# A change to a kernel

A Trainium2 kernel in Tile for eight cores. Each change is traced through the code before it is run; then its result is given, and at the end why.

## The inputs

From the reference program:

~~~python
kernel_name = 'mk_adj_resnorm_d4_adj_r2_7f3ae9'
~~~

The reference program's inputs, by name, type and shape, before any split over the cores:

~~~text
x: bfloat16 [8, 1500, 64]
adj: bfloat16 [8, 1500, 1500]
L0_gnn_kernel: bfloat16 [4, 64, 16]
L0_gnn_attention_kernel: bfloat16 [4, 64, 16]
L0_gnn_attention_kernel_2: bfloat16 [4, 64, 16]
L0_gnn_bias: bfloat16 [1, 1, 4, 16]
L2_gnn_weight: bfloat16 [64, 64]
L2_gnn_bias: bfloat16 [64]
~~~

## The kernel

This version passes the check below.

~~~python
import numpy as np
import concourse.bass as bass
import concourse.tile as tile
from concourse import mybir
from concourse.kernels.custom_comms.mesh import tile_mesh_allgather_device
F32 = mybir.dt.float32
BF16 = mybir.dt.bfloat16
F16 = mybir.dt.float16
ALU = mybir.AluOpType
ACT = mybir.ActivationFunctionType
AX = mybir.AxisListType
ET = mybir.EngineType
P = 128
T = 12
N = 1500
J0 = [min(P * t, N - P) for t in range(T)]
DUP = P * T - N
C = 3
TC = T // C
CO = [0, 512, 1024]
CW = [512, 512, N - 1024]
NP = 1536
H = 4
D = 16
F = 64
BIG = 2048.0
EPS = 1e-5
GROUPS = [list(range(8))]
ACT_EVERY = 7
AHEAD = 4
NX = 1488
def input_shard_spec():
    m = ("core_a", "core_b", "hbm")
    return {"x": (m, None, None), "adj": (m, None, None)}
def kernel(tc, ins, outs):
    nc = tc.nc
    x_in, a_in, out = ins["x"], ins["adj"], outs[0]
    ident_np = np.eye(P, dtype=np.float32)
    ident_d = nc.inline_tensor(ident_np, name="ident_c")
    with tc.sbuf_pool(name="const", bufs=1) as cp, tc.sbuf_pool(name="big", bufs=1) as bp:
        xb = cp.tile([P, T, F], BF16, name="xb")
        nc.sync.dma_start(out=xb[:, 0:TC], in_=x_in[0][0:TC * P].rearrange("(t p) f -> p t f", p=P))
        idf = cp.tile([P, P], F32, name="idf")
        nc.scalar.dma_start(out=idf[:], in_=ident_d[:, :])
        kst = cp.tile([F, 3, H, D], BF16, name="kst")
        for i, nm in enumerate(("L0_gnn_attention_kernel", "L0_gnn_attention_kernel_2", "L0_gnn_kernel")):
            nc.scalar.dma_start(out=kst[:, i], in_=ins[nm].rearrange("h f d -> f h d"))
        epst = cp.tile([P, 1], F32, name="epst")
        nc.vector.memset(epst[:], EPS)
        dummy = cp.tile([P, 1], F32, name="dummy")
        nc.scalar.activation(out=dummy[:], in_=epst[:], func=ACT.Exp)
        nc.scalar.dma_start(out=xb[:, TC:T - 1], in_=x_in[0][TC * P:(T - 1) * P].rearrange("(t p) f -> p t f", p=P))
        nc.scalar.dma_start(out=xb[:, T - 1], in_=x_in[0][N - P:N])
        at, mt = [], []
        for u in range(T):
            at.append(bp.tile([P, NP], BF16, name=f"at{u}"))
            mt.append(bp.tile([P, N], F16, name=f"mt{u}"))
            nc.sync.dma_start_transpose(out=at[u][:, 0:NX], in_=a_in[0][0:NX, J0[u]:J0[u] + P])
        tl = cp.tile([P, T, 16], BF16, name="tl")
        nc.sync.dma_start_transpose(out=tl[:, 0:T - 1, :], in_=a_in[0][N - 16:N, 0:(T - 1) * P])
        nc.sync.dma_start_transpose(out=tl[:, T - 1, :], in_=a_in[0][N - 16:N, N - P:N])
        bias0 = cp.tile([P, F], BF16, name="bias0")
        nc.sync.dma_start(out=bias0[:], in_=ins["L0_gnn_bias"].rearrange("a b h d -> (a b) (h d)").broadcast_to([P, F]))
        ww = cp.tile([128, F], BF16, name="ww")
        nc.sync.dma_start(out=ww[0:64], in_=ins["L2_gnn_weight"][:, :])
        nc.sync.dma_start(out=ww[64:128], in_=ins["L2_gnn_weight"][:, :])
        bias2 = cp.tile([P, F], BF16, name="bias2")
        nc.sync.dma_start(out=bias2[:], in_=ins["L2_gnn_bias"].rearrange("(a f) -> a f", a=1).broadcast_to([P, F]))
        kz = cp.tile([F, H + 1, P], BF16, name="kz")
        nc.vector.memset(kz[:], 0.0)
        fs = cp.tile([P, H, N], F16, name="fs")
        fo = cp.tile([P, N], F16, name="fo")
        ft = cp.tile([P, T, H, D + 1], F16, name="ft")
        xt = cp.tile([F, N], BF16, name="xt")
        idb = cp.tile([P, P], BF16, name="idb")
        nc.vector.tensor_copy(out=idb[:], in_=idf[:])
        id4 = cp.tile([P, P], F16, name="id4")
        for h in range(H):
            nc.gpsimd.tensor_copy(out=kz[:, h, 32 * h:32 * h + D], in_=kst[:, 0, h])
        nc.vector.tensor_copy(out=kz[:, H].rearrange("f (h d) -> f h d", h=H)[:, :, 0:D], in_=kst[:, 1])
        nc.vector.tensor_scalar(out=id4[:], in0=idf[:], scalar1=4.0, scalar2=None, op0=ALU.mult)
        mhalf = cp.tile([P, TC], F32, name="mhalf")
        nc.gpsimd.memset(mhalf[:], -0.5)
        nc.gpsimd.memset(ft[:, :, :, D:D + 1], 1.0)
        x0f = cp.tile([P, T, F], F32, name="x0f")
        x0h = cp.tile([P, T, F + 1], F16, name="x0h")
        def undup(tile_ap):
            nc.gpsimd.memset(tile_ap[0:DUP], 0.0)
        def bc(ap, n):
            return ap.unsqueeze(2).to_broadcast([P, n, F])
        def layernorm(pool, y, n, o16, o32, tag, light=False):
            ve = nc.gpsimd if light else nc.vector
            s1 = pool.tile([P, n], F32, name="s1" + tag)
            nc.vector.reduce_sum(out=s1[:], in_=y, axis=AX.X)
            sq = pool.tile([P, n, F], F32, name="sq" + tag)
            if light:
                nc.gpsimd.tensor_tensor(out=sq[:], in0=y, in1=y, op=ALU.mult)
            else:
                nc.scalar.activation(out=sq[:], in_=y, func=ACT.Square)
            s2 = pool.tile([P, n], F32, name="s2" + tag)
            nc.vector.reduce_sum(out=s2[:], in_=sq[:], axis=AX.X)
            nm = pool.tile([P, n], F32, name="nm" + tag)
            ve.tensor_scalar(out=nm[:], in0=s1[:], scalar1=-1.0 / F, scalar2=0.0, op0=ALU.mult, op1=ALU.add)
            v = pool.tile([P, n], F32, name="v" + tag)
            ve.tensor_tensor(out=v[:], in0=s1[:], in1=nm[:], op=ALU.mult)
            ve.tensor_tensor(out=v[:], in0=v[:], in1=s2[:], op=ALU.add)
            rs = pool.tile([P, n], F32, name="rs" + tag)
            if light:
                nc.gpsimd.tensor_scalar(out=v[:], in0=v[:], scalar1=1.0 / F, scalar2=EPS, op0=ALU.mult, op1=ALU.add)
                nc.gpsimd.tensor_tensor(out=rs[:], in0=v[:], in1=mhalf[:, 0:n], op=ALU.pow)
            else:
                nc.scalar.activation(out=rs[:], in_=v[:], func=ACT.Sqrt, scale=1.0 / F, bias=epst[0:P])
                nc.vector.reciprocal(out=rs[:], in_=rs[:])
            yc = pool.tile([P, n, F], F32, name="yc" + tag)
            nc.gpsimd.tensor_tensor(out=yc[:], in0=y, in1=bc(nm[:], n), op=ALU.add)
            ve.tensor_tensor(out=o16, in0=yc[:], in1=bc(rs[:], n), op=ALU.mult)
            if o32 is not None:
                nc.gpsimd.tensor_tensor(out=o32, in0=yc[:], in1=bc(rs[:], n), op=ALU.mult)
        with tc.psum_pool(name="pm", bufs=1) as pm, tc.psum_pool(name="ps", bufs=7) as psp, \
                tc.sbuf_pool(name="wk", bufs=5) as wk, tc.sbuf_pool(name="we", bufs=10) as we, tc.sbuf_pool(name="lnp", bufs=2) as lnp:
            tmp = {}
            def xpose(c):
                tp = psp.tile([F, TC, P], BF16, name="sc")
                tmp["x", c] = tp
                for k in range(TC):
                    nc.tensor.transpose(tp[:, k, :], xb[:, TC * c + k], idb[:])
            def xpose_out(c):
                tp = tmp["x", c]
                w = CW[c] // P * P
                nc.vector.tensor_copy(out=xt[:, CO[c]:CO[c] + w], in_=tp[:].rearrange("f k p -> f (k p)")[:, 0:w])
                if w < CW[c]:
                    nc.vector.tensor_copy(out=xt[:, CO[c] + w:CO[c] + CW[c]], in_=tp[:, TC - 1, P - (CW[c] - w):P])
            def project(c, i):
                pp = psp.tile([P, 512], F32, name="sc")
                tmp["p", c, i] = pp
                nc.tensor.matmul(pp[:, 0:CW[c]], lhsT=kz[:, i], rhs=xt[:, CO[c]:CO[c] + CW[c]], start=True, stop=True)
            def project_out(c, i, act):
                pp = tmp["p", c, i]
                cs = slice(CO[c], CO[c] + CW[c])
                dst = fo[:, cs] if i == H else fs[:, i, cs]
                if act:
                    nc.scalar.copy(out=dst, in_=pp[:, 0:CW[c]])
                else:
                    nc.vector.tensor_copy(out=dst, in_=pp[:, 0:CW[c]])
            def feats(c):
                pp = psp.tile([P, TC, H, D], F32, name="sc")
                tmp["f", c] = pp
                for k in range(TC):
                    u = TC * c + k
                    nc.tensor.matmul(pp[:, k].rearrange("p h d -> p (h d)"), lhsT=xt[:, J0[u]:J0[u] + P], rhs=kst[:, 2].rearrange("f h d -> f (h d)"), start=True, stop=True)
            def feats_out(c):
                nc.vector.tensor_copy(out=ft[:, TC * c:TC * c + TC, :, 0:D], in_=tmp["f", c][:])
                if c == C - 1:
                    undup(ft[:, T - 1])
            def masks(c, u):
                cs = slice(CO[c], CO[c] + CW[c])
                if c == C - 1:
                    nc.gpsimd.tensor_copy(out=at[u][:, NX:N], in_=tl[:, u, 16 - (N - NX):16])
                nc.gpsimd.tensor_scalar(out=mt[u][:, cs], in0=at[u][:, cs], scalar1=BIG, scalar2=-BIG, op0=ALU.mult, op1=ALU.add)
            units = [(c, u, h) for c in range(C) for u in range(T) for h in range(H)]
            NU = len(units)
            UPC = NU // C
            sct, rt, et, accs = {}, {}, {}, {}
            def on_act(q):
                return q % ACT_EVERY == ACT_EVERY - 1
            def score(q):
                c, u, h = units[q]
                sc = psp.tile([P, 512], F32, name="sc")
                sct[q] = sc
                nc.tensor.matmul(sc[:, 0:CW[c]], lhsT=fo[:, J0[u]:J0[u] + P], rhs=fs[:, h, CO[c]:CO[c] + CW[c]], start=True, stop=False, skip_group_check=True)
            def lrelu(q):
                c, u, h = units[q]
                r = wk.tile([P, 512], F16, name="r")
                rt[q] = r
                if on_act(q):
                    nc.scalar.activation(out=r[:, 0:CW[c]], in_=sct[q][:, 0:CW[c]], func=ACT.Relu)
                else:
                    nc.vector.scalar_tensor_tensor(out=r[:, 0:CW[c]], in0=sct[q][:, 0:CW[c]], scalar=0.0, in1=mt[u][:, CO[c]:CO[c] + CW[c]], op0=ALU.max, op1=ALU.add)
            def expo(q):
                c, u, h = units[q]
                sc = sct[q]
                w = CW[c]
                nc.tensor.matmul(sc[:, 0:w], lhsT=id4[:], rhs=rt[q][:, 0:w], start=False, stop=True, skip_group_check=True)
                e = we.tile([P, 512], BF16, name="e")
                if on_act(q):
                    e0 = wk.tile([P, 512], BF16, name="e0")
                    nc.scalar.activation(out=e0[:, 0:w], in_=sc[:, 0:w], func=ACT.Exp, scale=0.05)
                    nc.gpsimd.tensor_tensor(out=e[:, 0:w], in0=e0[:, 0:w], in1=at[u][:, CO[c]:CO[c] + w], op=ALU.mult)
                else:
                    nc.scalar.activation(out=e[:, 0:w], in_=sc[:, 0:w], func=ACT.Exp, scale=0.05)
                et[q] = e
            def attend(q):
                c, u, h = units[q]
                first = c not in accs
                if first:
                    accs[c] = pm.tile([P, TC, H, D + 1], F32, name="acc")
                for k in range(TC):
                    o = J0[TC * c + k] - CO[c]
                    nc.tensor.matmul(accs[c][:, k, h, :], lhsT=et[q][:, o:o + P], rhs=ft[:, u, h, :], start=(first and k == 0), stop=(u == T - 1), skip_group_check=True)
            def evac(c):
                a = lnp.tile([P, TC, H, D + 1], F32, name="a")
                tmp["a", c] = a
                nc.scalar.copy(out=a[:], in_=accs[c][:])
            def finish_last():
                c = C - 1
                a = tmp["a", c]
                nc.scalar.activation(out=dummy[:], in_=a[:, 0, 0, 0:1], func=ACT.Sqrt, scale=0.0, bias=epst[0:P])
                den = lnp.tile([P, TC, H], F32, name="den")
                dv = a[:, :, :, D:D + 1].rearrange("p k h o -> p k (h o)")
                nc.vector.scalar_tensor_tensor(out=den[:], in0=dv, scalar=0.0, in1=dv, op0=ALU.is_equal, op1=ALU.add)
                nc.vector.reciprocal(out=den[:], in_=den[:])
                y = lnp.tile([P, TC, H, D], F32, name="y0")
                nc.vector.tensor_tensor(out=y[:], in0=a[:, :, :, 0:D], in1=den[:].unsqueeze(3).to_broadcast([P, TC, H, D]), op=ALU.mult)
                y3 = y[:].rearrange("p k h d -> p k (h d)")
                xs = slice(c * TC, (c + 1) * TC)
                nc.vector.tensor_tensor(out=y3, in0=y3, in1=bias0[:].unsqueeze(1).to_broadcast([P, TC, F]), op=ALU.add)
                nc.vector.scalar_tensor_tensor(out=y3, in0=y3, scalar=0.0, in1=xb[:, xs, :], op0=ALU.max, op1=ALU.add)
                layernorm(lnp, y3, TC, x0h[:, xs, 0:F], x0f[:, xs, :], "a")
                nc.gpsimd.memset(x0h[:, xs, F:F + 1], 1.0)
                undup(x0h[:, T - 1])
            def finish_steps(c):
                xs = slice(c * TC, (c + 1) * TC)
                a = tmp["a", c]
                den = lnp.tile([P, TC, H], F32, name="den")
                dv = a[:, :, :, D:D + 1].rearrange("p k h o -> p k (h o)")
                y = lnp.tile([P, TC, H, D], F32, name="y0")
                y3 = y[:].rearrange("p k h d -> p k (h d)")
                sq = lnp.tile([P, TC, F], F32, name="sqa")
                yc = lnp.tile([P, TC, F], F32, name="yca")
                s1, s2, nm, v, rs = [lnp.tile([P, TC], F32, name=nn) for nn in ("s1a", "s2a", "nma", "va", "rsa")]
                po, ve = nc.gpsimd, nc.vector
                return [
                    (1, lambda: ve.scalar_tensor_tensor(out=den[:], in0=dv, scalar=0.0, in1=dv, op0=ALU.is_equal, op1=ALU.add)),
                    (1, lambda: ve.reciprocal(out=den[:], in_=den[:])),
                    (2, lambda: po.tensor_tensor(out=y[:], in0=a[:, :, :, 0:D], in1=den[:].unsqueeze(3).to_broadcast([P, TC, H, D]), op=ALU.mult)),
                    (3, lambda: po.tensor_tensor(out=y3, in0=y3, in1=bias0[:].unsqueeze(1).to_broadcast([P, TC, F]), op=ALU.add)),
                    (7, lambda: ve.scalar_tensor_tensor(out=y3, in0=y3, scalar=0.0, in1=xb[:, xs, :], op0=ALU.max, op1=ALU.add)),
                    (8, lambda: ve.reduce_sum(out=s1[:], in_=y3, axis=AX.X)),
                    (8, lambda: po.tensor_tensor(out=sq[:], in0=y3, in1=y3, op=ALU.mult)),
                    (9, lambda: po.tensor_scalar(out=nm[:], in0=s1[:], scalar1=-1.0 / F, scalar2=0.0, op0=ALU.mult, op1=ALU.add)),
                    (9, lambda: po.tensor_tensor(out=v[:], in0=s1[:], in1=nm[:], op=ALU.mult)),
                    (10, lambda: po.tensor_tensor(out=yc[:], in0=y3, in1=bc(nm[:], TC), op=ALU.add)),
                    (12, lambda: ve.reduce_sum(out=s2[:], in_=sq[:], axis=AX.X)),
                    (13, lambda: po.tensor_tensor(out=v[:], in0=v[:], in1=s2[:], op=ALU.add)),
                    (13, lambda: po.tensor_scalar(out=v[:], in0=v[:], scalar1=1.0 / F, scalar2=EPS, op0=ALU.mult, op1=ALU.add)),
                    (14, lambda: po.tensor_tensor(out=rs[:], in0=v[:], in1=mhalf[:, 0:TC], op=ALU.pow)),
                    (16, lambda: po.tensor_tensor(out=x0h[:, xs, 0:F], in0=yc[:], in1=bc(rs[:], TC), op=ALU.mult)),
                    (17, lambda: po.tensor_tensor(out=x0f[:, xs, :], in0=yc[:], in1=bc(rs[:], TC), op=ALU.mult)),
                    (18, lambda: po.memset(x0h[:, xs, F:F + 1], 1.0)),
                ]
            todo = {}
            def at_step(q, f, *a):
                todo.setdefault(q, []).append((f, a))
            at_step(0, feats, 0)
            at_step(1, feats_out, 0)
            for c, q in ((1, 1), (2, 16)):
                at_step(q, xpose, c)
                at_step(q + 1, xpose_out, c)
                at_step(q + 2, project, c, H)
                at_step(q + 3, project_out, c, H, True)
                at_step(q + 5, feats, c)
                at_step(q + 6, feats_out, c)
                for h in range(H):
                    at_step(q + 10 + 20 * c + 3 * h, project, c, h)
                    at_step(q + 11 + 20 * c + 3 * h, project_out, c, h, h % 2 == 0)
            for c in range(C):
                for u in range(T):
                    if c or u >= 3:
                        at_step(max(0, UPC * c + 4 * u - 9), masks, c, u)
            attq = []
            with tc.manual_schedule(engines={ET.PE, ET.DVE, ET.Activation, ET.Pool}):
                xpose(0)
                xpose_out(0)
                project(0, H)
                project_out(0, H, True)
                for h in range(H):
                    project(0, h)
                    project_out(0, h, h % 2 == 1)
                for u in range(3):
                    masks(0, u)
                for q in range(AHEAD):
                    score(q)
                for q in range(NU + 8):
                    for f, a in todo.get(q, ()):
                        f(*a)
                    if q < NU:
                        if q + AHEAD < NU:
                            score(q + AHEAD)
                        if q + 2 < NU and on_act(q + 2):
                            lrelu(q + 2)
                        if not on_act(q):
                            lrelu(q)
                        expo(q)
                        attq.append((q + (5 if on_act(q) else 2), q))
                    for d, qq in sorted(attq):
                        c = units[qq][0]
                        if d <= q and not any(units[z][0] < c for _, z in attq):
                            attend(qq)
                            attq.remove((d, qq))
                            if ("a", c) not in tmp and q > UPC * (c + 1) and not any(units[z][0] == c for _, z in attq):
                                evac(c)
                                if c < C - 1:
                                    for w, f in finish_steps(c):
                                        at_step(q + w, f)
            finish_last()
        with tc.psum_pool(name="pl", bufs=1) as pl, tc.sbuf_pool(name="l1", bufs=1) as lp:
            HT = T // 2
            def stat(t, u):
                return at[u][:, J0[t]:J0[t] + P]
            def stat_fin(t, u):
                c, k = divmod(t, TC)
                return at[u][:, CO[c]:CO[c] + 4 * P].rearrange("j (p k) -> j k p", k=TC)[:, k, :]
            for u in range(T):
                nc.gpsimd.memset(at[u][:, N:NP], 0.0)
            a1 = [pl.tile([128, HT, F + 1], F32, name=f"a1_{i}") for i in range(2)]
            for u in range(T):
                for t in range(T):
                    nc.tensor.matmul(a1[t // HT][:, t % HT, :], lhsT=stat(t, u), rhs=x0h[:, u, :], start=(u == 0 and t % HT == 0), stop=(u == T - 1), skip_group_check=True)
            x1f = lp.tile([P, T, F], F32, name="x1f")
            x1h = lp.tile([P, T, F], F16, name="x1h")
            xbb = lp.tile([P, T, F], F32, name="xbb")
            for i in range(2):
                sl = slice(i * HT, (i + 1) * HT)
                dn = lp.tile([P, HT], F32, name=f"dn{i}")
                dz = lp.tile([P, HT], F32, name=f"dz{i}")
                nc.vector.tensor_scalar(out=dn[:], in0=a1[i][0:P, :, F], scalar1=1.0, scalar2=None, op0=ALU.add)
                nc.vector.tensor_scalar(out=dz[:], in0=dn[:], scalar1=0.0, scalar2=1.2e-38, op0=ALU.is_equal, op1=ALU.mult)
                nc.vector.tensor_add(out=dn[:], in0=dn[:], in1=dz[:])
                nc.vector.reciprocal(out=dn[:], in_=dn[:])
                y = lp.tile([P, HT, F], F32, name=f"y1{i}")
                nc.vector.tensor_tensor(out=y[:], in0=a1[i][0:P, :, 0:F], in1=x0f[:, sl], op=ALU.add)
                nc.vector.tensor_tensor(out=y[:], in0=y[:], in1=bc(dn[:], HT), op=ALU.mult)
                nc.vector.tensor_tensor(out=y[:], in0=y[:], in1=x0f[:, sl], op=ALU.add)
                layernorm(lp, y[:], HT, x1h[:, sl], x1f[:, sl], f"b{i}")
                if i == 1:
                    undup(x1h[:, T - 1])
                nc.gpsimd.tensor_tensor(out=xbb[:, sl], in0=x1f[:, sl], in1=bias2[:].unsqueeze(1).to_broadcast([P, HT, F]), op=ALU.add)
            agg = lp.tile([128, N], F16, name="agg")
            a2 = [pl.tile([128, 512], F32, name=f"a2_{c}") for c in range(C)]
            for u in range(T):
                q = 64 * (u % 2)
                for c in range(C):
                    nc.tensor.matmul(a2[c][q:q + 64, 0:CW[c]], lhsT=x1h[:, u, :], rhs=at[u][:, CO[c]:CO[c] + CW[c]], start=(u < 2), stop=(u >= T - 2), skip_group_check=True)
            for c in range(C):
                if c == 1:
                    nc.vector.tensor_copy(out=agg[:, CO[c]:CO[c] + CW[c]], in_=a2[c][:, 0:CW[c]])
                else:
                    nc.scalar.copy(out=agg[:, CO[c]:CO[c] + CW[c]], in_=a2[c][:, 0:CW[c]])
            o2 = [pl.tile([128, HT, F], F32, name=f"a1_{i}") for i in range(2)]
            x2s = lp.tile([P, T, F], F16, name="x2s")
            nc.gpsimd.memset(x2s[96:128, 2 * TC:], 0.0)
            x2h = lp.tile([P, T, F], F16, name="x2h")
            for t in range(T):
                nc.tensor.matmul(o2[t // HT][:, t % HT, :], lhsT=agg[:, J0[t]:J0[t] + P], rhs=ww[:], start=True, stop=True, skip_group_check=True)
            for i in range(2):
                sl = slice(i * HT, (i + 1) * HT)
                y = lp.tile([P, HT, F], F32, name=f"y2{i}")
                nc.vector.tensor_tensor(out=y[:], in0=o2[i][0:P], in1=xbb[:, sl], op=ALU.add)
                layernorm(lp, y[:], HT, x2h[:, sl], None, f"c{i}")
                for t in range(i * HT, (i + 1) * HT):
                    c, k = divmod(t, TC)
                    lo = DUP if t == T - 1 else 0
                    eng = nc.sync if t % 2 == 0 else nc.scalar
                    eng.dma_start(out=x2s[32 * k:32 * k + (P - lo) // 4, TC * c:TC * c + TC, :], in_=x2h[lo:P, t, :])
                if i == 1:
                    undup(x2h[:, T - 1])
            a3 = [pl.tile([128, HT, F], F32, name=f"a3_{i}") for i in range(2)]
            for u in range(T):
                for t in range(T):
                    nc.tensor.matmul(a3[t // HT][:, t % HT, :], lhsT=stat_fin(t, u), rhs=x2h[:, u, :], start=(u == 0 and t % HT == 0), stop=(u == T - 1), skip_group_check=True)
            mine = lp.tile([128, T, F], BF16, name="mine")
            for i in range(2):
                sl = slice(i * HT, (i + 1) * HT)
                y = lp.tile([P, HT, F], F32, name=f"y3{i}")
                nc.vector.scalar_tensor_tensor(out=y[:], in0=a3[i][0:P], scalar=0.5, in1=x2s[:, sl], op0=ALU.is_gt, op1=ALU.add)
                layernorm(lp, y[:], HT, mine[0:P, sl], None, f"d{i}")
            every = lp.tile([128, 8, T * F], BF16, name="every")
            tile_mesh_allgather_device(tc, every[:], mine[:].rearrange("p t f -> p (t f)"), "R p f -> S p R f", replica_groups=GROUPS)
            for b in range(8):
                eng = nc.sync if b % 2 == 0 else nc.scalar
                eng.dma_start(out=out[b][0:1024].rearrange("(c p k) f -> p c (k f)", c=2, k=TC), in_=every[:, b, 0:2 * TC * F].rearrange("p (c g) -> p c g", c=2))
                eng.dma_start(out=out[b][1024:N].rearrange("(p k) f -> p (k f)", k=TC), in_=every[0:(N - 1024) // TC, b, 2 * TC * F:])
~~~

## The check

Each version is built for the chip and then run in the instruction-level simulator with its race detector on. The run must end, and the outputs must be finite and agree with the reference within bounds. A version can fail by a data race, a semaphore race, a deadlock, NaN or inf, wrong values, a read of memory that it has not written, or a refusal by the build. The simulator fills memory that was never written with NaN and refuses most reads of bytes that still belong to an earlier tile. Tile gives a tile its slot at its first write; tiles of one tag take their slots in the order in which the code first writes them, while other ready work may be reordered; a deadlock over slots is found when the kernel is built.

## Change 1, to the kernel above

~~~diff
--- before.py
+++ after.py
@@ -27,7 +27,7 @@
 EPS = 1e-5
 GROUPS = [list(range(8))]
 ACT_EVERY = 7
-AHEAD = 4
+GS = 3
 NX = 1488
 def input_shard_spec():
     m = ("core_a", "core_b", "hbm")
@@ -66,18 +66,16 @@
         nc.sync.dma_start(out=ww[64:128], in_=ins["L2_gnn_weight"][:, :])
         bias2 = cp.tile([P, F], BF16, name="bias2")
         nc.sync.dma_start(out=bias2[:], in_=ins["L2_gnn_bias"].rearrange("(a f) -> a f", a=1).broadcast_to([P, F]))
-        kz = cp.tile([F, H + 1, P], BF16, name="kz")
+        kz = cp.tile([F, 2, H, 32], BF16, name="kz")
         nc.vector.memset(kz[:], 0.0)
-        fs = cp.tile([P, H, N], F16, name="fs")
+        fs = cp.tile([P, N], F16, name="fs")
         fo = cp.tile([P, N], F16, name="fo")
         ft = cp.tile([P, T, H, D + 1], F16, name="ft")
         xt = cp.tile([F, N], BF16, name="xt")
         idb = cp.tile([P, P], BF16, name="idb")
         nc.vector.tensor_copy(out=idb[:], in_=idf[:])
         id4 = cp.tile([P, P], F16, name="id4")
-        for h in range(H):
-            nc.gpsimd.tensor_copy(out=kz[:, h, 32 * h:32 * h + D], in_=kst[:, 0, h])
-        nc.vector.tensor_copy(out=kz[:, H].rearrange("f (h d) -> f h d", h=H)[:, :, 0:D], in_=kst[:, 1])
+        nc.vector.tensor_copy(out=kz[:, :, :, 0:D], in_=kst[:, 0:2])
         nc.vector.tensor_scalar(out=id4[:], in0=idf[:], scalar1=4.0, scalar2=None, op0=ALU.mult)
         mhalf = cp.tile([P, TC], F32, name="mhalf")
         nc.gpsimd.memset(mhalf[:], -0.5)
@@ -133,11 +131,11 @@
             def project(c, i):
                 pp = psp.tile([P, 512], F32, name="sc")
                 tmp["p", c, i] = pp
-                nc.tensor.matmul(pp[:, 0:CW[c]], lhsT=kz[:, i], rhs=xt[:, CO[c]:CO[c] + CW[c]], start=True, stop=True)
+                nc.tensor.matmul(pp[:, 0:CW[c]], lhsT=kz[:, i].rearrange("f h d -> f (h d)"), rhs=xt[:, CO[c]:CO[c] + CW[c]], start=True, stop=True)
             def project_out(c, i, act):
                 pp = tmp["p", c, i]
                 cs = slice(CO[c], CO[c] + CW[c])
-                dst = fo[:, cs] if i == H else fs[:, i, cs]
+                dst = (fs, fo)[i][:, cs]
                 if act:
                     nc.scalar.copy(out=dst, in_=pp[:, 0:CW[c]])
                 else:
@@ -167,26 +165,27 @@
                 c, u, h = units[q]
                 sc = psp.tile([P, 512], F32, name="sc")
                 sct[q] = sc
-                nc.tensor.matmul(sc[:, 0:CW[c]], lhsT=fo[:, J0[u]:J0[u] + P], rhs=fs[:, h, CO[c]:CO[c] + CW[c]], start=True, stop=False, skip_group_check=True)
+                hs = slice(32 * h, 32 * h + 32)
+                nc.tensor.matmul(sc[:, 0:CW[c]], lhsT=fo[hs, J0[u]:J0[u] + P], rhs=fs[hs, CO[c]:CO[c] + CW[c]], start=True, stop=on_act(q), skip_group_check=True)
             def lrelu(q):
                 c, u, h = units[q]
                 r = wk.tile([P, 512], F16, name="r")
                 rt[q] = r
-                if on_act(q):
-                    nc.scalar.activation(out=r[:, 0:CW[c]], in_=sct[q][:, 0:CW[c]], func=ACT.Relu)
-                else:
-                    nc.vector.scalar_tensor_tensor(out=r[:, 0:CW[c]], in0=sct[q][:, 0:CW[c]], scalar=0.0, in1=mt[u][:, CO[c]:CO[c] + CW[c]], op0=ALU.max, op1=ALU.add)
+                nc.vector.scalar_tensor_tensor(out=r[:, 0:CW[c]], in0=sct[q][:, 0:CW[c]], scalar=0.0, in1=mt[u][:, CO[c]:CO[c] + CW[c]], op0=ALU.max, op1=ALU.add)
             def expo(q):
                 c, u, h = units[q]
                 sc = sct[q]
                 w = CW[c]
-                nc.tensor.matmul(sc[:, 0:w], lhsT=id4[:], rhs=rt[q][:, 0:w], start=False, stop=True, skip_group_check=True)
                 e = we.tile([P, 512], BF16, name="e")
                 if on_act(q):
                     e0 = wk.tile([P, 512], BF16, name="e0")
+                    e1 = wk.tile([P, 512], BF16, name="e1")
                     nc.scalar.activation(out=e0[:, 0:w], in_=sc[:, 0:w], func=ACT.Exp, scale=0.05)
+                    nc.scalar.activation(out=e1[:, 0:w], in_=sc[:, 0:w], func=ACT.Exp, scale=0.25)
+                    nc.gpsimd.tensor_tensor(out=e0[:, 0:w], in0=e0[:, 0:w], in1=e1[:, 0:w], op=ALU.max)
                     nc.gpsimd.tensor_tensor(out=e[:, 0:w], in0=e0[:, 0:w], in1=at[u][:, CO[c]:CO[c] + w], op=ALU.mult)
                 else:
+                    nc.tensor.matmul(sc[:, 0:w], lhsT=id4[:], rhs=rt[q][:, 0:w], start=False, stop=True, skip_group_check=True)
                     nc.scalar.activation(out=e[:, 0:w], in_=sc[:, 0:w], func=ACT.Exp, scale=0.05)
                 et[q] = e
             def attend(q):
@@ -256,13 +255,12 @@
             for c, q in ((1, 1), (2, 16)):
                 at_step(q, xpose, c)
                 at_step(q + 1, xpose_out, c)
-                at_step(q + 2, project, c, H)
-                at_step(q + 3, project_out, c, H, True)
+                at_step(q + 2, project, c, 1)
+                at_step(q + 3, project_out, c, 1, True)
                 at_step(q + 5, feats, c)
                 at_step(q + 6, feats_out, c)
-                for h in range(H):
-                    at_step(q + 10 + 20 * c + 3 * h, project, c, h)
-                    at_step(q + 11 + 20 * c + 3 * h, project_out, c, h, h % 2 == 0)
+                at_step(q + 24, project, c, 0)
+                at_step(q + 25, project_out, c, 0, True)
             for c in range(C):
                 for u in range(T):
                     if c or u >= 3:
@@ -271,27 +269,25 @@
             with tc.manual_schedule(engines={ET.PE, ET.DVE, ET.Activation, ET.Pool}):
                 xpose(0)
                 xpose_out(0)
-                project(0, H)
-                project_out(0, H, True)
-                for h in range(H):
-                    project(0, h)
-                    project_out(0, h, h % 2 == 1)
+                project(0, 1)
+                project_out(0, 1, True)
+                project(0, 0)
+                project_out(0, 0, False)
                 for u in range(3):
                     masks(0, u)
-                for q in range(AHEAD):
+                for q in range(GS):
                     score(q)
                 for q in range(NU + 8):
                     for f, a in todo.get(q, ()):
                         f(*a)
                     if q < NU:
-                        if q + AHEAD < NU:
-                            score(q + AHEAD)
-                        if q + 2 < NU and on_act(q + 2):
-                            lrelu(q + 2)
+                        if q % GS == 1 and q + GS - 1 < NU:
+                            for z in range(q + GS - 1, min(q + 2 * GS - 1, NU)):
+                                score(z)
                         if not on_act(q):
                             lrelu(q)
                         expo(q)
-                        attq.append((q + (5 if on_act(q) else 2), q))
+                        attq.append((q + (6 if on_act(q) else 2), q))
                     for d, qq in sorted(attq):
                         c = units[qq][0]
                         if d <= q and not any(units[z][0] < c for _, z in attq):
~~~

### Trace

1. Diff, in order.
- `AHEAD = 4` becomes `GS = 3`.
- `kz` goes from `[F, H+1, P]` to `[F, 2, H, 32]`, `fs` from `[P, H, N]` to `[P, N]`. Five copies into `kz` become one.
- `project` and `project_out` take index 0 (`fs`) or 1 (`fo`).
- `score` contracts 32 partitions, `hs`, and sets `stop=on_act(q)`. It still writes tag `sc` (7 PSUM slots).
- `lrelu` loses its ScalarE branch.
- `expo`, on the act path: no `id4` matmul, a new tag `e1`, a second Exp and a Pool max.
- `at_step` numbers for the projections change. Scores are issued in threes. The act attend delay goes from 5 to 6.

2. Weights. `nc.vector.memset(kz[:], 0.0)` covers all of `kz`. Then `kz[:, :, :, 0:D] <- kst[:, 0:2]`, both `[64, 2, 4, 16]`. Index 0 is `attention_kernel`, which fed `fs`; index 1 is `kernel_2`, which fed `fo`. `kz[:, i].rearrange("f h d -> f (h d)")` is 128 contiguous columns, with head h at 32h..32h+15 and zeros in 32h+16..32h+31. `(fs, fo)[i]` matches. Every partition of `fs` and `fo` is written, the pads with 0.

3. Does the score keep its value? Before, `fs[:, h]` was zero outside head h, so the 128-row contraction equalled the head's 16 products. Now `fo[hs]` and `fs[hs]` contract rows 32h..32h+31, of which 16 are zero. The sum is the same.

4. Are the operands legal? Head 3 starts at partition 96. lhsT is `[32, 128]`, rhs `[32, 512]`, both fp16 in SBUF at the same start partition, and the output starts at partition 0. The Trainium skill's tensor-engine page admits row starts 0/32/64/96, with 32-row matmuls in distinct row groups running concurrently. No stated rule is broken. Any unseen builder default for 96 is not in the printed lines.

5. Can concurrent row tiles collide in PSUM? The Trainium skill's PSUM page warns that different row tiles may not write one bank at the same time. Each `score` takes its own `sc` tile of `[P,512]` F32, exactly 2 KiB, one bank. Scores 3, 4, 5 (h = 3, 0, 1) therefore write three banks. A slot returns only after ScalarE or VectorE has read the earlier tile, and that read waited for its matmul. The full-height `id4` matmul enters the same bank as score(q), but its rhs is `rt[q]`, which VectorE wrote after reading that score. So score, read, second matmul form a chain. `attend` writes only `acc`, in its own pool. No pair of writes is left open.

6. Accumulation. A non-act score has `start=True, stop=False`, then `id4` with `start=False`. M is 128 in both, so the score sets the bits over every quadrant and column that `id4` writes: it adds. An act score has `stop=True` and no follower, so ScalarE reads a closed group.

7. Act arithmetic. Before: exp(0.05(s + 4·max(s,0))) is exp(0.25s) for s>0 and exp(0.05s) otherwise. Now max(exp(0.05s), exp(0.25s)) selects the same branch, and `at[u]` multiplies afterwards. Overflow range is unchanged, since exp(0.25s) was already formed for positive s. The extra bf16 rounding matches that of the old `e0`. `rt[q]` is absent for act units, and the only reader, the `id4` matmul, sits in the else branch. No missing key.

8. Score coverage. Initially 0, 1, 2. q=1 issues 3..5, q=4 issues 6..8, q=46 issues 48..50, q=139 issues 141..143; at q=142 the test 144<144 is false. Each z is issued at the latest when q=z-2, before `lrelu(z)` and `expo(z)`.

9. Do seven `sc` slots suffice?
- Startup: xpose0, two projects, scores 0, 1, 2 and feats(0) make exactly seven tiles.
- q=1: `feats_out(0)` is emitted, then `xpose(1)`, then 3..5. Live: 1, 2, xpose1, 3, 4, 5, six.
- q=16: xpose2 plus 16..20, six. q=25: project(1,0) plus 25..29, six. q=40: project(2,0) plus 40..44, six.
- q=18, project(2,1): live 18, 19, 20 plus one.
No tile at the start waits for a release. If slots rotate, the eighth tile, xpose1, waits for xpose0, whose read came earlier; score 5 is the eleventh and waits for score 0 (fourth), whose expo came at q=0. No wait points forward.

10. Are projections early enough? `fo` chunk 1 is copied out at q=4; u=4 starts with score 16, issued at q=13. `fo` chunk 2 is out at 19; score 32 is issued at q=28 (30..32). `fs` chunk 1 is out at 26, needed at 46; chunk 2 at 41, needed by score 96 at q=94. `ft` chunks come out at 1, 7, 22, needed by attends at 2, 18 and 34. J0[11]=1372 lies inside chunk 2. No read comes ahead of its writer.

11. Masks. For c=0, u=3 they come at q=3 and `lrelu(12)` at q=12. The act path reads `at[u]` directly; for chunk 2, `masks` fills 1488..1499 at q=96+4u-9, before any unit of that u.

12. Other slots. `e` has 10: pending at most the latest three plus one act unit aged up to six, and a rotating slot needs e(q) gone by q+10. `e0`, `e1`, `r` have 5, and each is consumed within its own q. The in-place Pool max and the following Pool multiply use the same partitions, and Tile adds the dependency.

13. Chunk ends with delay 6. Act units are 6, 13, ..., 41, 48, ..., 90, 97, ..., 139. Chunk 0: 41 at q=47, 47 at q=49; evac at 49. Chunk 1's first attend is unit 49 at q=51, since 48 is act and due at 54. Its k=0 write has `start` and clears the bank for all four quadrants; the later h=0 columns find clear bits and overwrite. Chunk 1's 90 is due at 96 and 95 at 97; evac at 97. Chunk 2: 139 and 143 both at 145, inside the loop end 151; evac follows the second. `finish_steps` for chunk 1 ends at 115. Nothing is left unattended and no accumulator is reused early.

14. Space: `fs` gives back 9000 bytes per partition, `kz` 768, and `e1` adds 5120. Net shrinkage.

15. Weighing. No fault was found. The riskiest new access is the 32-row score at partition 96, concurrent with scores of other row groups. It is closed by `sc = psp.tile([P, 512], F32, name="sc")` giving each its own bank, and by 96 being a listed row start. What remains is a builder restriction on that start. The forecast is a pass.

Verdict before the run: it passes the check (chance of passing: 86 in 100).

### Result

The version was refused by the build.

~~~text
AssertionError: tensor_tensor on nc.gpsimd: max with in0 dt.bfloat16, in1 dt.bfloat16 and out dt.bfloat16 has no Pool-engine datapath: with a floating-point out the Pool engine runs only pow, or add, subtract and mult on floating-point inputs (neuron-cc: NCC_IBIR766 "the Pool engine only supports pow/add/subtract/mult for float TensorTensor", or NCC_IXCG966 / NCC_IXCG083 when in0 is a 32- or 64-bit integer); use nc.vector.tensor_tensor
~~~

## Trying a fix

The message refuses a `tensor_tensor` on `nc.gpsimd` whose op is max and whose in0, in1 and out are all bfloat16: with a floating-point out, Pool has only pow, or add, subtract and mult on floating-point inputs. The change added exactly one such line, in the act branch of `expo`: the in-place max of `e0` and `e1`, both BF16 tiles of `wk`. The first unit that reaches it is q=6, since `on_act` asks for q % 7 == 6. A repair can supply the larger of the two exponentials from an engine that has max. The call the message names, `nc.vector.tensor_tensor`, does so on the same SBUF tiles with the arithmetic untouched. The multiply by `at[u]` is a float mult and may stay on Pool. The other printed Pool `tensor_tensor` calls use add, mult or pow, so the slip stands nowhere else.

~~~diff
--- before.py
+++ after.py
@@ -183,5 +183,5 @@
                     nc.scalar.activation(out=e0[:, 0:w], in_=sc[:, 0:w], func=ACT.Exp, scale=0.05)
                     nc.scalar.activation(out=e1[:, 0:w], in_=sc[:, 0:w], func=ACT.Exp, scale=0.25)
-                    nc.gpsimd.tensor_tensor(out=e0[:, 0:w], in0=e0[:, 0:w], in1=e1[:, 0:w], op=ALU.max)
+                    nc.vector.tensor_tensor(out=e0[:, 0:w], in0=e0[:, 0:w], in1=e1[:, 0:w], op=ALU.max)
                     nc.gpsimd.tensor_tensor(out=e[:, 0:w], in0=e0[:, 0:w], in1=at[u][:, CO[c]:CO[c] + w], op=ALU.mult)
                 else:
~~~

VectorE accepts a bfloat16 max, and Tile orders it after both Exps and before the Pool multiply. No tile or slot is added. In the fixed VectorE order the max of q stands before `lrelu(q + 1)`; it waits only for the score of q, issued earlier, so no wait cycle arises. What remains is a fault the refusal hid, such as the 32-row operands at partition 96, though nothing printed speaks against them. A pass is likely. Chance of passing: 88 in 100.

The patched version passed the check.

The build accepts the patched version and the check passes, so the hidden fault that the forecast allowed for, at partition 96, did not show; the version was not run on a chip. The try's words that the max of q "waits only for the score of q" were too narrow: it waits for both Exps of q, and through them for what stands before them on ScalarE. All of that is issued earlier, so its conclusion that no cycle arises holds. The patch cures the fault for the check. It keeps both Exps and the Pool multiply, and gives up only the placement of the max on Pool: VectorE now carries it for the 20 act units. Nothing else printed needs the same mend.

## Why change 1 failed

Which ops an engine takes depends on the dtypes too, and the build settles it line by line, whatever the schedule or the data. The rule comes from the build's message. Before the change an act unit took its nonlinearity from a Relu on ScalarE followed by the `id4` matmul, and Pool had only the multiply by `at[u]`, so no maximum reached Pool.

On a chip. The build refuses this version, so no program exists and nothing reaches a chip.

The trace in hindsight. Step 7's arithmetic holds, but it checked only the values of "max(exp(0.05s), exp(0.25s))", not whether Pool has the op. Step 12 looked at "The in-place Pool max" only for ordering and slots, and step 4 tested operand legality for the score matmul alone. The legality of the new pair of engine and op was assumed.

The printed code gave a hint, not proof: every Pool `tensor_tensor` in the passing kernel uses `mult`, `add` or `pow`, while each `ALU.max` sits in an `nc.vector.scalar_tensor_tensor`. The Trainium skill's GPSIMD page sends elementwise max to VectorE, but as a matter of speed, which does not settle legality.

Step 15 ranked the partition-96 score as the riskiest access and wrote "What remains is a builder restriction on that start". That was false: the restriction that remained was on the Pool max. The patched version keeps the partition-96 scores as they were and passes.

To carry over. When a change adds an ALU op on the Pool engine, check engine, op and dtype together: with a floating-point output, Pool `tensor_tensor` takes only pow, or add, subtract and mult on floating-point inputs, so a float `tensor_tensor` `max` belongs on the Vector engine.
